# A change to a kernel

A Trainium2 kernel in raw Bass. Each change is traced through the code before it is run; then its result is given, and at the end why.

## The inputs

From the reference program:

~~~python
kernel_name = 'mk_macaron_d2_jaxref_r8_58c84e'
~~~

The reference program's inputs, by name, type and shape:

~~~text
L0_attn_x: float32 [32, 256, 128]
L0_attn_W_qkv: float32 [384, 128]
L0_attn_b_qkv: float32 [384]
L0_ffn_router_w: float32 [128, 8]
L0_ffn_w1: float32 [8, 128, 512]
L0_ffn_b1: float32 [8, 512]
L0_ffn_w2: float32 [8, 512, 128]
L0_ffn_b2: float32 [8, 128]
L0_ffn_gamma: float32 [8, 128]
L0_ffn_beta: float32 [8, 128]
L1_attn_w_q: float32 [128, 1024]
L1_attn_w_k: float32 [128, 1024]
L1_attn_w_v: float32 [128, 1024]
L1_attn_w_o: float32 [1024, 128]
L1_attn_rel_bias_table: float32 [32, 16]
L1_ffn_w_gate: float32 [352, 128]
L1_ffn_w_up: float32 [352, 128]
L1_ffn_w_down: float32 [128, 352]
~~~

## The kernel

This version passes the check below. Parts that the changes do not touch are left out, as marked.

~~~python
from contextlib import ExitStack
import numpy as np
import concourse.bass as bass
import concourse.mybir as mybir
F32 = mybir.dt.float32
F16 = mybir.dt.float16
I32 = mybir.dt.int32
U32 = mybir.dt.uint32
ALU = mybir.AluOpType
ACT = mybir.ActivationFunctionType
AX = mybir.AxisListType
P = 128
D = 128
SEQ = 256
BATCH = 32
TOKENS = BATCH * SEQ
TILES = TOKENS // P
GT = 4
GROUPS = TILES // GT
GN = GT * P
SEQ_TILES = SEQ // P
GROUP_SEQS = GN // SEQ
# ... lines 23 to 25 left out
class Memory:
# ... lines 27 to 38 left out
    def sb(self, name, shape, dtype=F32):
        return self.stack.enter_context(self.nc.sbuf_tensor(self.prefix + name, shape, dtype))
    def ps(self, name, shape, dtype=F32):
        return self.stack.enter_context(self.nc.psum_tensor(self.prefix + name, shape, dtype))
    def sem(self, name):
        self.sems.append(self.stack.enter_context(self.nc.semaphore(self.prefix + name)))
        return self.sems[-1]
class Chain:
    def __init__(self, eng, sem):
        self.eng, self.sem, self.n = eng, sem, 0
# ... lines 49 to 99 left out
def loop_groups(eng, first, last, body):
    if last > first:
        with eng.Fori(first, last) as i:
            body(i)
# ... lines 104 to 111 left out
def decay_attention(nc, name, x_res, ident, wqkv_dram, bqk_dram, bv_dram, decay_dram, combine):
    with ExitStack() as stack:
# ... lines 114 to 122 left out
        val = m.sb("val", [P, GT, D])
# ... lines 124 to 131 left out
        v_ps = m.ps("v_ps", [P, GT, D])
        s_ps = [m.ps(f"s_ps{b}", [P, 512]) for b in range(GROUP_SEQS)]
        o_ps = m.ps("o_ps", [P, GT, D])
# ... lines 135 to 154 left out
        def _(v):
# ... lines 156 to 164 left out
            def values(i):
                v.wait_ge(v_done, i + 1)
                v.tensor_tensor(val[:], v_ps[:], bv[:].unsqueeze(1).to_broadcast([P, GT, D]), ALU.add).then_inc(v_ready, 1)
            def body(i):
                chain.restart()
                for b in range(GROUP_SEQS):
                    v.wait_ge(s_done, i * GROUP_SEQS + (b + 1))
                    v.tensor_tensor(sT[:, b, :], s_ps[b][:, 0:3 * P], decay[:], ALU.mult).then_inc(s_ready, 1)
                if there(i, 3):
                    statistics(i + 3)
                v.wait_ge(o_done, i + 1)
                xg = x_res[:, bass.ds(i * GT, GT), :]
                v.tensor_tensor(xg, o_ps[:], xg, ALU.add).then_inc(o_free, 1)
                if there(i, 1):
                    values(i + 1)
            v.sem_inc(o_free, 1)
# ... lines 181 to 185 left out
            loop_and_peel(v, 0, 3, body)
        @block.scalar
        def _(act):
            def normalise(i):
# ... lines 190 to 192 left out
                for r in range(GT):
                    ins = act.activation(z[:, r:r + 1, :], x_res[:, bass.ds(i * GT + r, 1), :], ACT.Identity,
                                         bias=shift[:, r:r + 1], scale=ln.rstd[:, r:r + 1])
                ins.then_inc(z_ready, 1)
            def turned(i):
                act.wait_ge(z_turned, i + 1)
                act.activation(zT[:], z_ps[:], ACT.Copy).then_inc(zT_ready, 1)
# ... lines 200 to 204 left out
            def body(i):
                if there(i, 1):
                    act.wait_ge(s_done, (i + 1) * GROUP_SEQS)
                    projections(i + 1)
                    act.wait_ge(v_done, i + 2)
                if there(i, 2):
                    turned(i + 2)
                if combine and there(i, 4):
                    combine.weigh_second(act, i + 4)
                if there(i, 3):
                    normalise(i + 3)
# ... lines 216 to 228 left out
            loop_and_peel(act, 0, 4, body)
        @block.tensor
        def _(pe):
# ... lines 232 to 238 left out
            def project(i):
# ... lines 240 to 244 left out
                for r in range(GT):
                    ins = pe.matmul(v_ps[:, r, :], zT[:, r * P:(r + 1) * P], wqkv[:, 2 * D:3 * D], start=True, stop=True)
# ... lines 247 to 255 left out
            def outputs(i):
                pe.wait_ge(v_ready, i + 1)
                pe.wait_ge(o_free, i + 1)
                for b in range(GROUP_SEQS):
                    pe.wait_ge(s_ready, i * GROUP_SEQS + (b + 1))
                    t = b * SEQ_TILES
                    pe.matmul(o_ps[:, t, :], sT[:, b, 0:P], val[:, t, :], start=True, stop=True)
                    pe.matmul(o_ps[:, t + 1, :], sT[:, b, P:2 * P], val[:, t, :], start=True, stop=False)
                    ins = pe.matmul(o_ps[:, t + 1, :], sT[:, b, 2 * P:3 * P], val[:, t + 1, :], start=False, stop=True)
                ins.then_inc(o_done, 1)
            def body(i):
                scores(i)
                if there(i, 1):
                    project(i + 1)
                if there(i, 2):
                    turn(i + 2)
                outputs(i)
# ... lines 273 to 276 left out
            loop_and_peel(pe, 0, 3, body)
EXPERTS = 8
# ... lines 279 to 319 left out
def route_tokens(nc, name, x_res, ident, a, w, dram_rows, scattered, stream):
    with ExitStack() as stack:
# ... lines 322 to 328 left out
        before = m.sb("before", [P, P], F16)
# ... lines 330 to 343 left out
        taken = m.sb("taken", [P, EXPERTS])
# ... lines 345 to 360 left out
        t_ps = [m.ps(f"t_ps{b}", [P, GN]) for b in range(2)]
        r_ps = m.ps("r_ps", [P, STEP, EXPERTS])
        f_ps = m.ps("f_ps", [P, STEP, EXPERTS])
        n_ps = m.ps("n_ps", [P, EXPERTS])
# ... lines 365 to 369 left out
        carried = m.sem("carried")
# ... lines 371 to 374 left out
        def step_pairs(eng, pair, behind_first=None):
# ... lines 376 to 378 left out
            loop_groups(eng, 1, STEPS // 2 - 1, pair)
            pair(STEPS // 2 - 1)
        def behind(j, s, n):
            return not isinstance(j, int) or 0 <= 2 * j + s + n < STEPS
# ... lines 383 to 405 left out
        def _(v):
            chain = Chain(v, link)
            def statistics(i, first):
                if stream and isinstance(i, int) and i % 2 == 0 and i // 2 < STREAM_PARTS:
# ... lines 410 to 415 left out
            def choose(j, s):
# ... lines 417 to 425 left out
                v.tensor_tensor(spread[:, tiles], top[:, :, 1], top[:, :, 0], ALU.subtract).then_inc(spread_ready, 1)
# ... lines 427 to 434 left out
                chain.link(v.tensor_tensor(free[:], f_ps[:], taken[:].unsqueeze(1).to_broadcast([P, STEP, EXPERTS]), ALU.add))
                v.tensor_tensor(taken[:], taken[:], n_ps[:], ALU.add)
# ... lines 437 to 444 left out
            def pair(j):
                chain.restart()
                if stream and not isinstance(j, int):
# ... lines 448 to 453 left out
            def keep_low_w1():
                for e in range(EXPERTS):
                    v.wait_ge(w1_ready, 2 * e + 1)
                    v.scalar_tensor_tensor(w["w1_low"][:, e, :, :], w1[:, e, :, :], W1_SCALE, w["w1_high"][:, e, :, :],
                                           ALU.mult, ALU.subtract).then_inc(w1_ready, 1)
            def tables():
                chain.link(v.tensor_tensor(count[:], taken[:], region_start[:], ALU.subtract))
# ... lines 461 to 469 left out
                chain.link(v.tensor_tensor(rise[:, 1:EXPERTS + 1], offset[:, 1:EXPERTS + 1], offset[:, 0:EXPERTS], ALU.subtract))
# ... lines 471 to 487 left out
            chain.link(v.tensor_copy(taken[:], region_start[:]))
            step_pairs(v, pair, keep_low_w1)
            v.tensor_copy(tail[:], taken[0:1, :]).then_inc(tail_ready, 1)
# ... lines 491 to 495 left out
        def _(act):
            def normalise(j, s):
# ... lines 498 to 501 left out
                for r in range(STEP):
                    ins = act.activation(z[s][:, r:r + 1, 0, 0:D], x_res[:, bass.ds(i * STEP + r, 1), :], ACT.Identity,
                                         bias=shift[:, r:r + 1], scale=ln.rstd[:, r:r + 1])
                ins.then_inc(z_ready, 1)
            def second_copy(s):
                act.activation(z[s][:, :, 1, 0:D], z[s][:, :, 0, 0:D], ACT.Copy).then_inc(z_doubled, 1)
            def turned(i):
                for half in range(2):
                    act.wait_ge(z_turned, i * 2 + (half + 1))
                    act.activation(zT[:, half * GN:(half + 1) * GN], t_ps[half][:], ACT.Copy).then_inc(zT_ready, 1)
# ... lines 512 to 517 left out
            def keep_high_w1():
                act.wait_ge(weights_loaded, 16 * 5)
                for e in range(EXPERTS):
                    if e > 0:
                        act.wait_ge(w1_ready, 2 * e)
                    act.activation(w["w1_high"][:, e, :, :], w1[:, e, :, :], ACT.Copy, scale=W1_SCALE).then_inc(w1_ready, 1)
            step_pairs(act, pair, keep_high_w1)
            act.wait_ge(spread_ready, STEPS)
            act.activation(tanh[:], spread[:], ACT.Tanh, scale=0.5).then_inc(tanh_ready, 1)
# ... lines 527 to 559 left out
        def _(pool):
            def pair(j):
                for s in range(2):
                    pool.wait_ge(target_ready, j * 2 + (s + 1))
                    pool.sem_inc(carried, 1)
                    pool.wait_ge(z_doubled, j * 2 + (s + 1))
                    pool.sem_inc(carried, 1)
# ... lines 567 to 573 left out
def run_experts(nc, name, ident, w, dram_rows, dram_results, returned):
    with ExitStack() as stack:
# ... lines 576 to 588 left out
        t_ps = [m.ps(f"t_ps{b}", [P, BLOCK_ROWS]) for b in range(SET)]
        h_ps = [m.ps(f"h_ps{b}", [P, 2, BLOCK_ROWS]) for b in range(CHUNKS // 2)]
        o_ps = [m.ps(f"o_ps{b}", [P, SET_TILES, D]) for b in range(2)]
        link, z_turned, high_ready, low_ready = m.sem("link"), m.sem("z_turned"), m.sem("high_ready"), m.sem("low_ready")
# ... lines 593 to 597 left out
        carried = m.sem("carried")
# ... lines 599 to 603 left out
        def set_rings(eng, ring, unrolled=1):
            for j in range(unrolled):
                ring(j)
            loop_groups(eng, unrolled, SETS // RING - 1, ring)
            ring(SETS // RING - 1)
        def behind(j, q, n):
            return not isinstance(j, int) or 0 <= RING * j + q + n < SETS
        def early(n, first):
            return isinstance(n, int) and n < first
        def load_values(table, kind, highest):
            _, values = nc.values_load_multi_w_load_instructions(
                table, engines=[kind], min_val=0, max_val=highest,
                skip_runtime_bounds_check_because="counted up from zero in whole blocks and clamped where the table is made")
# ... lines 617 to 625 left out
        def _(sp):
# ... lines 627 to 639 left out
            def ring(j):
                for q in range(RING):
                    n = j * RING + q
                    if behind(j, q, 3):
                        if not early(n, 1):
                            sp.wait_ge(z_turned, n * SET)
                            sp.sem_inc(carried, 1)
                            sp.wait_ge(zb_ready, n)
                            sp.sem_inc(carried, 1)
                            sp.wait_ge(slot_ready, n)
                            sp.sem_inc(carried, 1)
                        load_rows(n + 3, (q + 3) % RING)
                        load_b2(n + 3, (q + 3) % RING)
                    if behind(j, q, 1):
                        if not early(n, 3):
                            sp.wait_ge(result_ready, n - 2)
                            sp.sem_inc(carried, 1)
# ... lines 657 to 714 left out
        def _(act):
            def keep_high(n, b):
# ... lines 717 to 719 left out
                act.activation(zT_high[:, b, :], t_ps[b][:], ACT.Copy, scale=EXPERT_Z_SCALE).then_inc(high_ready, 1)
            def hidden(n, b, e):
                for half in range(HALVES):
                    act.wait_ge(h_done, (n * SET + b) * HALVES + (half + 1))
                    for c in range(half * 2, half * 2 + 2):
                        ins = act.activation(hT[:, b, c, :], h_ps[half][:, c % 2, :], ACT.Gelu, scale=1.0 / (EXPERT_Z_SCALE * W1_SCALE),
# ... lines 726 to 736 left out
            def there_is(j, n):
                return not isinstance(j, int) or 2 * j + n < SETS
# ... lines 739 to 746 left out
            loop_groups(act, 1, SETS // 2 - 1, pair)
            pair(SETS // 2 - 1)
        @block.vector
        def _(v):
            chain = Chain(v, link)
            def keep_low(n, b):
                v.wait_ge(high_ready, n * SET + (b + 1))
                v.scalar_tensor_tensor(zT_low[:, b, :], t_ps[b][:], EXPERT_Z_SCALE, zT_high[:, b, :], ALU.mult, ALU.subtract)\
# ... lines 755 to 771 left out
            def normalise(n, nth, q):
                s = q % 2
                v.wait_ge(affine_loaded[q], nth * SET_LOADS + SET_LOADS)
                for r in range(SET_TILES):
                    at = s * SET_TILES + r
                    ins = v.scalar_tensor_tensor(scaled[s][:, r, :], res[s][:, r, :], ln.mv[:, at, 0:1],
                                                 affine[q][:, r // BLOCK_TILES, GAMMA, :], ALU.subtract, ALU.mult)
# ... lines 779 to 810 left out
        def _(pool):
            def add_b2(n, nth, q):
                pool.wait_ge(z_loaded[q], nth * SET_LOADS + SET_LOADS)
                pool.sem_inc(carried, 1)
                pool.wait_ge(b2_loaded[q], nth * SET_LOADS + SET_LOADS)
                pool.sem_inc(carried, 1)
                if not early(n, RING):
                    pool.wait_ge(o_free, n - (RING - 1))
                    pool.sem_inc(carried, 1)
# ... lines 820 to 823 left out
            def take_slots(n, nth, q):
                if not early(n, RING):
                    pool.wait_ge(returned[q % 2], (nth * (RING // 2) + q // 2 - 1) * SET_RETURNS)
                    pool.sem_inc(carried, 1)
                pool.tensor_copy(slot[q][:], z[q][:, :, D:ROW].bitcast(U32).rearrange("p t o -> p (t o)")).then_inc(slot_ready, 1)
            def give_back(n, q):
                pool.wait_ge(result_ready, n + 1)
                pool.sem_inc(carried, 1)
                pool.wait_ge(slot_ready, n + 1)
                pool.sem_inc(carried, 1)
# ... lines 834 to 852 left out
class Combine:
# ... lines 854 to 858 left out
    def allocate(self, m, groups):
# ... lines 860 to 863 left out
        self.carried = m.sem("carried")
    def load(self, sp, i, first):
        for h in range(self.HALVES):
            if not (isinstance(i, int) and i == 0):
                sp.wait_ge(self.landed[h], i * 16)
                sp.sem_inc(self.carried, 1)
            if h == 0 and first > 0:
                sp.wait_ge(self.added, i - (first - 1))
                sp.sem_inc(self.carried, 1)
# ... lines 873 to 877 left out
    def load_all(self, sp):
        self.load(sp, 0, 0)
        loop_groups(sp, 1, self.groups, lambda i: self.load(sp, i, 0))
        loop_groups(sp, self.groups, GROUPS, lambda i: self.load(sp, i, self.groups))
    def weigh_second(self, act, i, first=0):
        for r in range(GT):
# ... lines 884 to 887 left out
            ins = act.activation(got, got, ACT.Copy, scale=self.gate[:, 1, t])
        ins.then_inc(self.weighted, 1)
    def add(self, v, i, first=0):
# ... lines 891 to 899 left out
        v.sem_inc(self.carried, 1)
# ... lines 901 to 905 left out
        v.sem_inc(self.carried, 1)
# ... lines 907 to 918 left out
class Fp4:
    def __init__(self, mem, name, width):
        self.width, self.blocks = width, width // FP4_BLOCK
        self.peak = mem.sb(name + "_peak", [P, self.blocks])
        self.scale = mem.sb(name + "_scale", [P, self.blocks])
# ... lines 924 to 933 left out
    def scales_of_peaks(self, v, chain):
        chain.link(v.tensor_scalar(self.scale[:], self.peak[:], 1.0 / FP4_MAX, 1e-12, ALU.mult, ALU.max))
        chain.link(v.reciprocal(self.inverse[:], self.scale[:]))
# ... lines 937 to 947 left out
    def round_back(self, eng):
        return eng.tensor_tensor(self.steps[:], self.steps[:], self.power[:], ALU.subtract)
# ... lines 950 to 953 left out
    def rescale(self, eng, out):
        return eng.tensor_tensor(self.blocked(out), self.blocked(self.steps[:]), self.per_block(self.scale[:]), ALU.mult)
class Fp4Stream:
    def __init__(self, mem, name, width, peak):
        self.width, self.blocks, self.peak = width, width // FP4_BLOCK, peak
        self.raised = mem.sb(name + "_raised", [P, self.blocks])
        self.scale = mem.sb(name + "_scale", [P, self.blocks])
# ... lines 961 to 972 left out
    def scales(self, v, floor):
        return v.scalar_tensor_tensor(self.scale[:], self.peak, 1.0 / FP4_MAX, floor[:].to_broadcast([P, self.blocks]),
# ... lines 975 to 982 left out
    def size(self, act, sized, part=0, parts=1):
        at, size = self.width // parts * part, self.width // parts
        return act.activation(sized, self.ratio[:, at:at + size], ACT.Abs, scale=STEP_SCALE)
# ... lines 986 to 988 left out
    def round_back(self, v, sized, part=0, parts=1):
        at, size = self.width // parts * part, self.width // parts
        steps = self.steps[:, at:at + size]
        return v.scalar_tensor_tensor(steps, sized, ROUND, steps, ALU.max, ALU.subtract, reverse1=True)
    def rescale(self, eng, out):
        return eng.tensor_tensor(self.blocked(out), self.blocked(self.steps[:]), self.per_block(self.scale[:], self.blocks), ALU.mult)
class Fp4Weights:
    HALVES = 2 * CHUNK_COUNT * P
    LOADS = 16 * (2 * CHUNK_COUNT + 1)
    def __init__(self, m, w_up_gate, w_down, ident, a):
# ... lines 999 to 1001 left out
        self.t_ps = [m.ps(f"w_ps{n}", [P, CHUNK_COUNT * P]) for n in range(3)]
# ... lines 1003 to 1030 left out
    def keep(self, act):
        act.wait_ge(self.turned, 3)
        for n in range(2):
            act.activation(self.w_up_gate[:, n * INNER:(n + 1) * INNER], self.t_ps[n][:, 0:INNER], ACT.Copy).then_inc(self.kept, 1)
        for c, (_, size) in enumerate(INNER_CHUNKS):
            act.activation(self.w_down[0:size, c, :], self.t_ps[2][0:size, c * P:(c + 1) * P], ACT.Copy).then_inc(self.kept, 1)
        act.wait_ge(self.kept, 2 + CHUNK_COUNT)
def fp4_ffn(nc, name, x_res, ident, w_up_gate, w_down, ln, raw_there, out_dram):
    with ExitStack() as stack:
# ... lines 1040 to 1050 left out
        gate_ps = m.ps("gate_ps", [P, PAIR, 512])
        up_ps = m.ps("up_ps", [P, PAIR, 512])
        t_ps = m.ps("t_ps", [P, GN])
        o_ps = m.ps("o_ps", [P, GT, D])
        size_ps = m.ps("size_ps", [P, PAIR, 512])
# ... lines 1056 to 1067 left out
        stored, carried = m.sem("stored"), m.sem("carried")
        block = stack.enter_context(nc.Block())
        def groups_in_order(eng, body):
            loop_and_peel(eng, 2, 3, body)
        @block.sync
        def _(sp):
            def store(i):
                sp.wait_ge(o_free, i + 2)
                sp.sem_inc(carried, 1)
                sp.dma_start(out_dram[:, bass.ds(i * GT, GT), :], x_res[:, bass.ds(i * GT, GT), :]).then_inc(stored, 16)
            if out_dram is not None:
                loop_groups(sp, 0, GROUPS, store)
                sp.wait_ge(stored, 16 * GROUPS)
        @block.vector
        def _(v):
# ... lines 1083 to 1123 left out
            def body(i):
                chain.restart()
                hidden(i, 0)
                if there(i, -1):
                    h_round(i - 1, 0)
                if there(i, 1):
                    z_round(i + 1)
                if there(i, -1):
                    h_round(i - 1, 1)
                hidden(i, 1)
                h_scales(i)
                if there(i, -2):
                    add_output(i - 2)
                if there(i, 2):
                    z_scales(i + 2)
            v.sem_inc(o_free, 1)
# ... lines 1140 to 1149 left out
            groups_in_order(v, body)
            chain.restart()
            for half in range(HALVES):
                h_round(GROUPS - 1, half)
            add_output(GROUPS - 2)
            add_output(GROUPS - 1)
        @block.gpsimd
        def _(pool):
# ... lines 1158 to 1176 left out
            def body(i):
                if there(i, 1):
                    z_rescale(i + 1)
                if there(i, -1):
                    h_rescale(i - 1)
                h_divide(i)
                if there(i, 2):
                    z_divide(i + 2)
# ... lines 1185 to 1188 left out
            groups_in_order(pool, body)
            h_rescale(GROUPS - 1)
        @block.scalar
        def _(act):
            def normalise(i):
                if there(i, -1):
                    act.wait_ge(z_divided, i)
                for r in range(GT):
                    t = bass.ds(i * GT + r, 1)
                    ins = act.activation(z[:, r * D:(r + 1) * D], x_res[:, t, :].rearrange("p t d -> p (t d)"), ACT.Identity,
                                         bias=shift[:, t], scale=ln.rstd[:, t])
# ... lines 1200 to 1213 left out
            def z_turn(i):
# ... lines 1215 to 1217 left out
                act.activation(zqT[:], t_ps[:], ACT.Copy).then_inc(zqT_ready, 1)
# ... lines 1219 to 1223 left out
            def h_turn(i, r):
                act.wait_ge(h_turned, i * GT + (r + 1))
                act.activation(hqT[r % 2][:], t_ps[:, 0:CHUNK_COUNT * P].rearrange("p (c t) -> p c t", t=P),
                               ACT.Copy).then_inc(hqT_ready, 1)
            def finish(i):
                if not isinstance(i, int) or i >= 2:
                    h_turn(i - 2, 0)
                h_size(i - 1, 1)
            def body(i):
                if there(i, -1):
                    finish(i)
                gates(i, 1)
                if there(i, -2):
                    h_turn(i - 2, 1)
                if there(i, -1):
                    h_size(i - 1, 2)
                if there(i, 1):
                    z_size(i + 1)
                if there(i, -1):
                    h_size(i - 1, 3)
                if there(i, -2):
                    h_turn(i - 2, 2)
                if there(i, 2):
                    normalise(i + 2)
                if there(i, -2):
                    h_turn(i - 2, 3)
                if there(i, 1):
                    z_turn(i + 1)
                    gates(i + 1, 0)
                h_size(i, 0)
# ... lines 1254 to 1260 left out
            groups_in_order(act, body)
            last = GROUPS - 1
            finish(GROUPS)
# ... lines 1264 to 1271 left out
        def _(pe):
# ... lines 1273 to 1281 left out
            def project(ps, done, half, n):
                for q in range(PAIR):
                    r = half * PAIR + q
                    ins = pe.matmul(ps[:, q, 0:INNER], zqT[:, r * P:(r + 1) * P], w_up_gate[:, n * INNER:(n + 1) * INNER],
# ... lines 1286 to 1296 left out
            def h_turn(i, r):
                if r == 0:
# ... lines 1299 to 1301 left out
                    else:
                        pe.wait_ge(zqT_ready, GROUPS)
# ... lines 1304 to 1317 left out
            def body(i):
                ahead, behind = there(i, 1), there(i, -1)
                if ahead:
                    z_turn(i + 1)
                    project_gate(i + 1, 0)
                    project_up(i + 1, 0)
                if behind:
                    h_turn(i - 1, 0)
                if ahead:
                    project_gate(i + 1, 1)
                if behind:
                    h_turn(i - 1, 1)
                    down(i - 1, 0)
                if ahead:
                    project_up(i + 1, 1)
                if behind:
                    h_turn(i - 1, 2)
                    down(i - 1, 1)
                    h_turn(i - 1, 3)
                    down(i - 1, 2)
                    down(i - 1, 3)
# ... lines 1339 to 1343 left out
            groups_in_order(pe, body)
            last = GROUPS - 1
# ... lines 1346 to 1350 left out
HEADS = 16
# ... lines 1352 to 1355 left out
QUAD = 4
QUADS = HEADS // QUAD
PROBS = 4
Z_SCALE = 2.0 ** 8
A_SCALE = 2.0 ** 4
QK_SCALE = 2.0 ** 5
B_SCALE = 2.0 ** 4
VALUE_SCALE = 2.0 ** 4
PROB_SCALE = 2.0 ** 15
SCORE_SCALE = QK_SCALE * QK_SCALE
QUAD_PAIRS = QUAD // 2
Q, K, V = range(3)
FIRST_BANK = ((Q, 0), (Q, 1), (V, 0), (V, 2))
SECOND_BANK = ((K, 0), (K, 1), (V, 1), (V, 3))
UNITS = GROUP_SEQS * QUAD
GROUP_UNITS = QUADS * UNITS
DISTANCES = 2 * SEQ
class PositionBias:
    def __init__(self, nc, m, bias, a):
# ... lines 1375 to 1379 left out
        self.reversed = m.sb("reversed", [P, SEQ_TILES, HEADS, SEQ])
        self.vec_ps = m.ps("vec_ps", [P, DISTANCES])
# ... lines 1382 to 1386 left out
    def skew(self, sp):
# ... lines 1388 to 1390 left out
        for t in range(SEQ_TILES):
# ... lines 1392 to 1396 left out
    def keep(self, act):
        act.wait_ge(self.picked, 1)
        act.activation(self.vec[:], self.vec_ps[0:HEADS, :], ACT.Copy).then_inc(self.kept, 1)
    def turn_round(self, act):
        act.wait_ge(self.skewed, 16 * SEQ_TILES)
        for t in range(SEQ_TILES):
            act.activation(self.bias[:, t, :, :], self.reversed[:, t, :, ::-1], ACT.Copy, scale=SCORE_SCALE).then_inc(self.bias_ready, 1)
        act.wait_ge(self.bias_ready, SEQ_TILES)
def combine_and_prepare(nc, name, x_res, ident, bias, w_up_gate, w_down, norms, combine, a):
    with ExitStack() as stack:
# ... lines 1407 to 1410 left out
        if combine:
            combine.allocate(m, GROUPS // 2)
# ... lines 1413 to 1422 left out
        def _(act):
# ... lines 1424 to 1427 left out
            def weigh_groups(first, last, base):
                loop_groups(act, first, last, lambda i: combine.weigh_second(act, i, base))
            if combine:
                combine.weigh_second(act, 0)
                weigh_groups(1, GROUPS // 2, 0)
            position.turn_round(act)
            weights.keep(act)
            if combine:
                weigh_groups(GROUPS // 2, GROUPS, GROUPS // 2)
        @block.vector
        def _(v):
# ... lines 1439 to 1444 left out
            if combine:
                complete(0)
                loop_groups(v, 1, GROUPS // 2, complete)
            weights.quantise(v, chain)
            if combine:
                loop_groups(v, GROUPS // 2, GROUPS, lambda i: complete(i, GROUPS // 2))
def bias_attention(nc, name, x_res, ident, bias, norms, a):
    with ExitStack() as stack:
# ... lines 1453 to 1458 left out
        b_high = m.sb("b_high", [P, HEADS, D], F16)
        b_low = m.sb("b_low", [P, HEADS, D], F16)
        z = m.sb("z", [P, GT, D])
        shift = m.sb("shift", [P, TILES])
        zT = m.sb("zT", [P, 2, GN], F16)
        keyT = m.sb("keyT", [P, 2, GN], F16)
        qkT = [m.sb(f"qkT{b}", [P, 2, 2, QUAD_PAIRS, GN], F16) for b in range(2)]
# ... lines 1466 to 1471 stand in the diff
        total = [m.sb(f"total{b}", [P, SEQ_TILES]) for b in range(PROBS)]
        inverse = [m.sb(f"inverse{b}", [P, SEQ_TILES]) for b in range(PROBS)]
        probT = [m.sb(f"probT{b}", [P, 2, SEQ_TILES, SEQ], F16) for b in range(2)]
        outT = [m.sb(f"outT{b}", [P, SEQ]) for b in range(GROUP_SEQS)]
        s_ps = [m.ps(f"s_ps{b}", [P, SEQ_TILES, SEQ]) for b in range(2)]
        t_ps = [m.ps(f"t_ps{b}", [P, SEQ_TILES, SEQ]) for b in range(2)]
        o_ps = [m.ps(f"o_ps{b}", [P, 2, SEQ]) for b in range(GROUP_SEQS)]
        act_ps = m.ps("act_ps", [P, 512])
        v_ps = m.ps("v_ps", [P, QUAD * D])
        loaded, link = m.sem("loaded"), m.sem("link")
        stats_ready, z_ready, act_done, act_taken = m.sem("stats_ready"), m.sem("z_ready"), m.sem("act_done"), m.sem("act_taken")
        v_done, v_high, v_taken = m.sem("v_done"), m.sem("v_high"), m.sem("v_taken")
        s_done, max_ready, prob_ready = m.sem("s_done"), m.sem("max_ready"), m.sem("prob_ready")
        turned, probT_high, probT_low = m.sem("turned"), m.sem("probT_high"), m.sem("probT_low")
        exp_ready, inverse_ready = m.sem("exp_ready"), m.sem("inverse_ready")
        o_done, o_kept, o_turned, o_added = ([m.sem(f"{key}{b}") for b in range(GROUP_SEQS)]
                                             for key in ("o_done", "o_kept", "o_turned", "o_added"))
        qk_split, b_done, b_kept = m.sem("qk_split"), m.sem("b_done"), m.sem("b_kept")
        moved = [[m.sem(f"{key}_moved{pair}") for pair in range(QUAD_PAIRS)] for key in ("q", "k")]
# ... lines 1491 to 1496 stand in the diff
        Z_BEHIND, Z_UNIT = (2, 0), 2 * UNITS + 1
        OUT_SCALE = 1.0 / (PROB_SCALE * VALUE_SCALE)
        HIGH, LOW = range(2)
        def kept(g, part, use):
            of, n = use
            return (val[g % 2][:, part, n, :], VALUE_SCALE / (Z_SCALE * B_SCALE)) if of == V else \
                (qkT[g % 2][:, part, of, n, :], QK_SCALE / (Z_SCALE * A_SCALE))
        def last_group(i):
            return isinstance(i, int) and i == GROUPS - 1
        def g_use(i, g, n):
            return i * ACT_USES + (ACT_LEAD + g * QUAD + n + (1 if (g, n) > Z_BEHIND and not last_group(i) else 0))
        def z_use(i):
            return i * ACT_USES + (ACT_LEAD + Z_BEHIND[0] * QUAD + Z_BEHIND[1] + 1)
        def first_group(i):
            return isinstance(i, int) and i == 0
        def g_ready(i, g, n):
            if g > 0:
                return g_use(i, g - 1, n) + 1
            return ACT_LEAD if first_group(i) else g_use(i - 1, QUADS - 1, n) + 1
        def v_number(i, g, n):
            return i * (QUADS * GT) + (g * GT + n)
        def z_number(i):
            return 1 if first_group(i) else z_use(i - 1) + 1
        def g_number(i, g, n):
            if g > 0:
                return g_use(i, g - 1, n) + 1
            return 2 + n if first_group(i) else g_use(i - 1, QUADS - 1, n) + 1
        def a_heads(n):
            first = n // 2 * 2 * QUAD + n % 2
            return slice(first, n // 2 * 2 * QUAD + 2 * QUAD, 2)
        def a_bank(n):
            return (s_ps + t_ps)[n][:].rearrange("p t (h d) -> p (t h) d", d=D)
        def quad_of(k):
            return k // UNITS
# ... lines 1531 to 1536 left out
        def follows(i, g):
            return (i, g + 1) if g + 1 < QUADS else (i + 1, 0)
        def early(i, k, n):
            return isinstance(i, int) and i * GROUP_UNITS + k < n
        def v_slot_behind(i, k, first, ahead):
            g, j = quad_of(k), k % UNITS
            if j - 1 in V_SLOTS:
                return (*follows(i, g), V_SLOTS.index(j - 1)) if g + 1 < QUADS or ahead else None
# ... lines 1545 to 1548 left out
        def _(sp):
# ... lines 1550 to 1559 left out
            def move_queries(pair, g):
                for h, own, other in halves():
                    for part, to in ((HIGH, own), (LOW, other)):
# ... lines 1563 to 1567 left out
            def stack_quad(i, g):
                if not (first_group(i) and g < 2):
                    sp.wait_ge(s_done, i * GROUP_UNITS + (g - 1) * UNITS)
                    sp.sem_inc(carried, 1)
                for pair in range(QUAD_PAIRS):
                    sp.wait_ge(act_taken, g_ready(i, g, pair))
                    sp.sem_inc(carried, 1)
                    move_queries(pair, g)
                    sp.wait_ge(v_taken, v_number(i, g, pair) + 1)
                    sp.sem_inc(carried, 1)
                    move_keys(pair, g)
            def group(i, ahead):
                keep_keys(i)
                for g in range(1, QUADS):
                    stack_quad(i, g)
                if ahead:
# ... lines 1584 to 1586 left out
            loop_groups(sp, 1, GROUPS - 1, lambda i: group(i, True))
            group(GROUPS - 1, False)
        @block.vector
        def _(v):
            chain = Chain(v, link)
            def statistics_behind(i):
                v.wait_ge(o_added[1], i + 1)
                v.sem_inc(max_begun, 1)
                norms.raw(v, i * GT, GT, x_res)
            def biased_max(i, k):
                h = quad_of(k) * QUAD + k % QUAD
# ... lines 1598 to 1600 left out
                v.sem_inc(max_begun, 1)
                for t in range(SEQ_TILES):
                    ins = v.tensor_tensor_reduce(neg[k % 2][:, t, :], s_ps[k % 2][:, t, :], bias[:, t, h, :], -1.0 / SCORE_SCALE, HUGE,
                                                 ALU.add, ALU.min, neg_max[k % 2][:, t:t + 1])
                ins.then_inc(max_ready, 1)
            def invert(i, k):
                v.wait_ge(exp_ready, i * GROUP_UNITS + (k + 1))
                v.reciprocal(inverse[k % PROBS][:], total[k % PROBS][:]).then_inc(inverse_ready, 1)
            def keep_low_probT(i, k):
                v.wait_ge(probT_high, i * GROUP_UNITS + (k + 1))
# ... lines 1611 to 1616 stand in the diff
            def keep_low_z(i):
                v.wait_ge(high_ready, z_number(i))
# ... lines 1619 to 1624 stand in the diff
            def add_output(i, b):
                v.wait_ge(o_turned[b], i + 1)
                xs = x_res[:, bass.ds(i * GT + b * SEQ_TILES, SEQ_TILES), :]
                v.tensor_tensor(xs, o_ps[b][:, 1, :].rearrange("p (t d) -> p t d", d=D), xs, ALU.add).then_inc(o_added[b], 1)
            def body(i, first, ahead):
                for k in range(GROUP_UNITS):
                    g, j = quad_of(k), k % UNITS
                    has_next = g + 1 < QUADS or ahead
                    if k == Z_UNIT + 1 and ahead:
                        keep_low_z(i + 1)
                    before = unit_before(i, k, 1)
                    if before:
                        keep_low_probT(*before)
                    if k + 1 < GROUP_UNITS or ahead:
                        invert(*unit_behind(i, k, 1))
                    if j - 1 in G_SLOTS and has_next:
                        keep_low_first(*follows(i, g), G_SLOTS.index(j - 1))
                    slot = v_slot_behind(i, k, first, ahead)
                    if slot:
                        keep_low_second(*slot)
                    if k + 3 < GROUP_UNITS or ahead:
                        biased_max(*unit_behind(i, k, 3))
                    if k == 0 and not first:
                        add_output(i - 1, 0)
                    if k == 4 and not first:
                        add_output(i - 1, 1)
                    if k == 5 and not first:
                        statistics_behind(i - 1)
            chain.restart()
            for n in range(QUADS):
                norms.raw(v, n * (TILES // QUADS), TILES // QUADS, x_res)
            for of in (Q, K):
                v.wait_ge(qk_split, 2 * of + 1)
                v.scalar_tensor_tensor(wqk_low[:, of], wqk[:, of], A_SCALE, wqk_high[:, of], ALU.mult, ALU.subtract).then_inc(qk_split, 1)
# ... lines 1659 to 1661 left out
            for n in range(QUADS):
                v.wait_ge(b_kept, 2 * n + 1)
                v.scalar_tensor_tensor(b_low[:, a_heads(n), :], a_bank(n), B_SCALE, b_high[:, a_heads(n), :], ALU.mult, ALU.subtract).then_inc(b_kept, 1)
            keep_low_z(0)
            for n in range(QUAD):
# ... lines 1667 to 1671 left out
            body(0, True, True)
            loop_groups(v, 1, GROUPS - 1, lambda i: body(i, False, True))
            body(GROUPS - 1, False, False)
            last = GROUPS - 1
# ... lines 1676 to 1680 left out
        def _(act):
            def normalise(i):
                for r in range(GT):
                    t = bass.ds(i * GT + r, 1)
                    ins = act.activation(z[:, r:r + 1, :], x_res[:, t, :], ACT.Identity, bias=shift[:, t], scale=norms.rstd[:, t])
                ins.then_inc(z_ready, 1)
            def exponent(i, k):
# ... lines 1688 to 1690 left out
                for t in range(SEQ_TILES):
                    ins = act.activation(prob[k % PROBS][:, t, :], neg[k % 2][:, t, :], ACT.Exp, bias=neg_max[k % 2][:, t:t + 1],
                                         scale=-1.0, accum_out=total[k % PROBS][:, t:t + 1])
                ins.then_inc(exp_ready, 1)
            def keep_high_probT(i, k):
                act.wait_ge(turned, i * GROUP_UNITS + (k + 1))
                act.activation(probT[k % 2][:, 0, :, :], t_ps[k % 2][:], ACT.Copy, scale=PROB_SCALE).then_inc(probT_high, 1)
# ... lines 1698 to 1709 stand in the diff
                act.wait_ge(o_done[b], i + 1)
                if not first_group(i):
                    act.wait_ge(o_turned[b], i)
                act.activation(outT[b][:], o_ps[b][:, 0, :], ACT.Copy, scale=OUT_SCALE).then_inc(o_kept[b], 1)
            def body(i, first, ahead):
                for k in range(GROUP_UNITS):
                    g, j = quad_of(k), k % UNITS
                    has_next = g + 1 < QUADS or ahead
                    if k == Z_UNIT + 1 and ahead:
                        take_high_z(z_use(i))
                    before = unit_before(i, k, 1)
                    if before:
# ... lines 1722 to 1728 stand in the diff
                    if k == 2 and not first:
                        keep_output(i - 1, 1)
                    if k == GROUP_UNITS - 2:
                        keep_output(i, 0)
                    if k + 2 < GROUP_UNITS or ahead:
                        exponent(*unit_behind(i, k, 2))
                    if k == Z_UNIT - 5 and ahead:
                        normalise(i + 1)
            act.preload_act_table_set("exp_and_others")
            act.wait_ge(loaded, 64)
            for of in (Q, K):
                if of > 0:
                    act.wait_ge(qk_split, 2 * of)
                act.activation(wqk_high[:, of], wqk[:, of], ACT.Copy, scale=A_SCALE).then_inc(qk_split, 1)
            act.wait_ge(stats_ready, 1)
            normalise(0)
            for n in range(QUADS):
                act.wait_ge(b_done, n + 1)
                if n > 0:
                    act.wait_ge(b_kept, 2 * n)
# ... lines 1749 to 1755 stand in the diff
            body(0, True, True)
            loop_groups(act, 1, GROUPS - 1, lambda i: body(i, False, True))
            body(GROUPS - 1, False, False)
            last = GROUPS - 1
            keep_high_probT(last, GROUP_UNITS - 1)
            keep_output(last, 1)
        @block.gpsimd
        def _(pool):
            def normalise(i, k):
                pool.wait_ge(inverse_ready, i * GROUP_UNITS + (k + 1))
# ... lines 1766 to 1779 stand in the diff
                pe.wait_ge(z_ready, i + 1)
                if not (isinstance(i, int) and i == 0):
                    pe.wait_ge(act_taken, number)
                for r in range(GT):
                    ins = pe.transpose(act_ps[:, r * P:(r + 1) * P], z[:, r, :], ident[:])
                ins.then_inc(act_done, 1)
            def three_passes(out, lhsT, rhs, start=True, stop=True):
# ... lines 1787 to 1789 left out
            def project(out, g, use):
                src = zT if g <= 1 else keyT
                of, n = use
                if of == V:
                    toks, heads = slice(n * P, (n + 1) * P), slice(g * QUAD, (g + 1) * QUAD)
# ... lines 1795 to 1798 left out
            def project_first(i, g, n, number):
                pe.wait_ge(act_taken, number)
                if g == 2 and n == 0:
                    pe.wait_ge(key_ready, i * 16 + 16)
                project(act_ps[:], g, FIRST_BANK[n]).then_inc(act_done, 1)
            def project_second(i, g, n):
                number = v_number(i, g, n)
                if not (isinstance(number, int) and number == 0):
                    pe.wait_ge(v_taken, number)
                project(v_ps[:], g, SECOND_BANK[n]).then_inc(v_done, 1)
            def scores(i, k):
                g, b, hd = quad_of(k), k % UNITS // QUAD, k % QUAD
                pair = hd // 2
                if b == 0 and hd % 2 == 0:
                    for of in (Q, K):
                        pe.wait_ge(moved[of][pair], (i * QUADS + (g + 1)) * 64)
# ... lines 1815 to 1817 left out
                for t in range(SEQ_TILES):
                    rows = slice(b * SEQ + t * P, b * SEQ + (t + 1) * P)
                    queries = q_stack[g % 2][:, hd, rows]
                    pe.matmul(s_ps[k % 2][:, t, :], queries, k_stack[g % 2][:, HIGH, hd, toks], start=True, stop=False)
                    ins = pe.matmul(s_ps[k % 2][:, t, :], queries, k_stack[g % 2][:, LOW, hd, toks], start=False, stop=True)
                ins.then_inc(s_done, 1)
            def turn_prob(i, k):
                pe.wait_ge(prob_ready, i * GROUP_UNITS + (k + 1))
                if not early(i, k, 2):
                    pe.wait_ge(probT_low, i * GROUP_UNITS + (k - 1))
                for t in range(SEQ_TILES):
                    for c in range(SEQ_TILES):
                        ins = pe.transpose(t_ps[k % 2][:, c, t * P:(t + 1) * P], prob[k % PROBS][:, t, c * P:(c + 1) * P], ident[:])
                ins.then_inc(turned, 1)
            def outputs(i, k):
# ... lines 1833 to 1840 stand in the diff
                cols = slice(hd * D, (hd + 1) * D)
                for c in range(SEQ_TILES):
                    r = b * SEQ_TILES + c
                    ins = three_passes(o_ps[b][:, 0, :], (val[g % 2][:, 0, r, cols], val[g % 2][:, 1, r, cols]),
                                       (probT[k % 2][:, 0, c, :], probT[k % 2][:, 1, c, :]),
                                       start=first and c == 0, stop=last and c == SEQ_TILES - 1)
                if last:
                    ins.then_inc(o_done[b], 1)
            def turn_output(i, b):
                pe.wait_ge(o_kept[b], i + 1)
                for t in range(SEQ_TILES):
                    ins = pe.transpose(o_ps[b][:, 1, t * D:(t + 1) * D], outT[b][:, t * P:(t + 1) * P], ident[:])
                ins.then_inc(o_turned[b], 1)
            def body(i, first, ahead):
                for k in range(GROUP_UNITS):
                    g, j = quad_of(k), k % UNITS
                    has_next = g + 1 < QUADS or ahead
                    if k + 3 < GROUP_UNITS or ahead:
                        scores(*unit_behind(i, k, 3))
                    before = unit_before(i, k, 2)
                    if before:
                        outputs(*before)
                    turn_prob(i, k)
                    if j in G_SLOTS and has_next:
                        n = G_SLOTS.index(j)
                        project_first(i, (g + 1) % QUADS, n, g_use(i, g, n))
                    if j in V_SLOTS and has_next:
                        project_second(*follows(i, g), V_SLOTS.index(j))
                    if k == Z_UNIT and ahead:
                        turn_z(i + 1, z_use(i))
                    if k == 3 and not first:
                        turn_output(i - 1, 1)
                    if k == GROUP_UNITS - 1:
                        turn_output(i, 0)
            pe.wait_ge(loaded, 64)
            for n in range(QUADS):
# ... lines 1877 to 1882 left out
            pe.wait_ge(b_kept, 2 * QUADS)
            for n in range(QUAD):
# ... lines 1885 to 1888 left out
            body(0, True, True)
            loop_groups(pe, 1, GROUPS - 1, lambda i: body(i, False, True))
            body(GROUPS - 1, False, False)
            last = GROUPS - 1
# ... lines 1893 to 1912 left out
def build(nc, a, out):
    x_dram = a["x"].rearrange("(t p) d -> p t d", p=P)
    out_dram = out.rearrange("(t p) d -> p t d", p=P)
    with ExitStack() as stack:
# ... lines 1917 to 1926 left out
        bias = m.sb("bias", [P, SEQ_TILES, HEADS, SEQ])
# ... lines 1928 to 2002 left out
~~~

## The check

Each version is built for the chip and then run in the instruction-level simulator with its race detector on. The run must end, and the outputs must be finite and agree with the reference within bounds. A version can fail by a data race, a semaphore race, a deadlock, NaN or inf, wrong values, a read of memory that it has not written, or a refusal by the build. The simulator fills memory that was never written with NaN and refuses most reads of bytes that still belong to an earlier tile.

## Change 1, to the kernel above

~~~diff
--- before.py
+++ after.py
@@ -1466,6 +1466,7 @@
         q_stack = [m.sb(f"q_stack{b}", [P, QUAD, GN], F16) for b in range(2)]
         k_stack = [m.sb(f"k_stack{b}", [P, 2, QUAD, GN], F16) for b in range(2)]
         val = [m.sb(f"val{b}", [P, 2, GT, QUAD * D], F16) for b in range(2)]
+        whole = [m.sb(f"whole{b}", [P, QUAD * D]) for b in range(2)]
         neg = [m.sb(f"neg{b}", [P, SEQ_TILES, SEQ]) for b in range(2)]
         neg_max = [m.sb(f"neg_max{b}", [P, SEQ_TILES]) for b in range(2)]
         prob = [m.sb(f"prob{b}", [P, SEQ_TILES, SEQ]) for b in range(PROBS)]
@@ -1491,6 +1492,7 @@
         carried = m.sem("carried")
         high_ready, key_ready = m.sem("high_ready"), m.sem("key_ready")
         max_begun = m.sem("max_begun")
+        value_high, value_ready = m.sem("value_high"), m.sem("value_ready")
         block = stack.enter_context(nc.Block())
         G_SLOTS, V_SLOTS = (0, 2, 4, 6), (1, 3, 5, 7)
         ACT_LEAD, ACT_USES = 1 + QUAD, HEADS + 1
@@ -1611,6 +1613,8 @@
                 v.scalar_tensor_tensor(probT[k % 2][:, 1, :, :], t_ps[k % 2][:], PROB_SCALE, probT[k % 2][:, 0, :, :],
                                        ALU.mult, ALU.subtract).then_inc(probT_low, 1)
             def keep_low_second(i, g, n):
+                if SECOND_BANK[n][0] == V:
+                    return
                 v.wait_ge(v_high, v_number(i, g, n) + 1)
                 (high, scale), (low, _) = (kept(g, part, SECOND_BANK[n]) for part in (HIGH, LOW))
                 v.scalar_tensor_tensor(low, v_ps[:], scale, high, ALU.mult, ALU.subtract).then_inc(v_taken, 1)
@@ -1619,6 +1623,8 @@
                 v.scalar_tensor_tensor(zT[:, 1, :], act_ps[:], Z_SCALE, zT[:, 0, :], ALU.mult, ALU.subtract)\
                     .then_inc(act_taken, 1)
             def keep_low_first(i, g, n):
+                if FIRST_BANK[n][0] == V:
+                    return
                 v.wait_ge(high_ready, g_number(i, g, n))
                 (high, scale), (low, _) = (kept(g, part, FIRST_BANK[n]) for part in (HIGH, LOW))
                 v.scalar_tensor_tensor(low, act_ps[:], scale, high, ALU.mult, ALU.subtract).then_inc(act_taken, 1)
@@ -1698,12 +1704,22 @@
             def take_high_z(number):
                 act.wait_ge(act_done, number + 1)
                 act.activation(zT[:, 0, :], act_ps[:], ACT.Copy, scale=Z_SCALE).then_inc(high_ready, 1)
-            def take_high_first(g, n, number):
+            def take_value(i, g, tile, ps, taken, taken_halves):
+                number = (i * QUADS + g) * GT + tile
+                if not (isinstance(number, int) and number < 2):
+                    act.wait_ge(value_ready, number - 1)
+                act.activation(whole[tile % 2][:], ps[:], ACT.Copy, scale=VALUE_SCALE / (Z_SCALE * B_SCALE)).then_inc(taken, 1)
+                act.sem_inc(taken_halves, 1)
+            def take_high_first(i, g, n, number):
                 act.wait_ge(act_done, number + 1)
+                if FIRST_BANK[n][0] == V:
+                    return take_value(i, g, FIRST_BANK[n][1], act_ps, act_taken, high_ready)
                 high, scale = kept(g, HIGH, FIRST_BANK[n])
                 act.activation(high, act_ps[:], ACT.Copy, scale=scale).then_inc(high_ready, 1)
             def take_high_second(i, g, n):
                 act.wait_ge(v_done, v_number(i, g, n) + 1)
+                if SECOND_BANK[n][0] == V:
+                    return take_value(i, g, SECOND_BANK[n][1], v_ps, v_taken, v_high)
                 high, scale = kept(g, HIGH, SECOND_BANK[n])
                 act.activation(high, v_ps[:], ACT.Copy, scale=scale).then_inc(v_high, 1)
             def keep_output(i, b):
@@ -1722,7 +1738,7 @@
                         keep_high_probT(*before)
                     if j - 1 in G_SLOTS and has_next:
                         n = G_SLOTS.index(j - 1)
-                        take_high_first((g + 1) % QUADS, n, g_use(i, g, n))
+                        take_high_first(*follows(i, g), n, g_use(i, g, n))
                     slot = v_slot_behind(i, k, first, ahead)
                     if slot:
                         take_high_second(*slot)
@@ -1749,7 +1765,7 @@
                 act.activation(b_high[:, a_heads(n), :], a_bank(n), ACT.Copy, scale=B_SCALE).then_inc(b_kept, 1)
             take_high_z(0)
             for n in range(QUAD):
-                take_high_first(0, n, 1 + n)
+                take_high_first(0, 0, n, 1 + n)
                 take_high_second(0, 0, n)
             exponent(0, 0)
             exponent(0, 1)
@@ -1766,14 +1782,32 @@
                 pool.tensor_tensor(prob[k % PROBS][:], prob[k % PROBS][:],
                                    inverse[k % PROBS][:].unsqueeze(2).to_broadcast([P, SEQ_TILES, SEQ]), ALU.mult)\
                     .then_inc(prob_ready, 1)
-            def body(i, ahead):
+            def halve_value(i, g, tile):
+                number = (i * QUADS + g) * GT + tile
+                if tile % 2 == 0:
+                    pool.wait_ge(act_taken, g_ready(i, g, 2 + tile // 2))
+                else:
+                    pool.wait_ge(v_taken, v_number(i, g, 2 + tile // 2) + 1)
+                pool.sem_inc(carried, 1)
+                pool.tensor_copy(val[g % 2][:, HIGH, tile, :], whole[tile % 2][:]).then_inc(value_high, 1)
+                pool.wait_ge(value_high, number + 1)
+                pool.tensor_tensor(val[g % 2][:, LOW, tile, :], whole[tile % 2][:], val[g % 2][:, HIGH, tile, :], ALU.subtract)\
+                    .then_inc(value_ready, 1)
+            def body(i, first, ahead):
                 for k in range(GROUP_UNITS):
+                    g, j = quad_of(k), k % UNITS
                     if k + 1 < GROUP_UNITS or ahead:
                         normalise(*unit_behind(i, k, 1))
+                    if j > QUAD and (g + 1 < QUADS or ahead):
+                        halve_value(*follows(i, g), j - QUAD - 1)
+                    if j == 0 and not (first and g == 0):
+                        halve_value(i, g, GT - 1)
+            for tile in range(GT):
+                halve_value(0, 0, tile)
             normalise(0, 0)
-            body(0, True)
-            loop_groups(pool, 1, GROUPS - 1, lambda i: body(i, True))
-            body(GROUPS - 1, False)
+            body(0, True, True)
+            loop_groups(pool, 1, GROUPS - 1, lambda i: body(i, False, True))
+            body(GROUPS - 1, False, False)
         @block.tensor
         def _(pe):
             def turn_z(i, number):
@@ -1833,8 +1867,7 @@
                 g, b, hd = quad_of(k), k % UNITS // QUAD, k % QUAD
                 first, last = g == 0 and hd == 0, g == QUADS - 1 and hd == QUAD - 1
                 if hd == 0:
-                    pe.wait_ge(act_taken, g_ready(i, g, 2 + b))
-                    pe.wait_ge(v_taken, v_number(i, g, 2 + b) + 1)
+                    pe.wait_ge(value_ready, (i * QUADS + g) * GT + (b * SEQ_TILES + SEQ_TILES))
                 if first and not first_group(i):
                     pe.wait_ge(o_added[b], i)
                 pe.wait_ge(probT_low, i * GROUP_UNITS + (k + 1))
~~~

### Trace

1. Hunks in order.
- `whole`: two new F32 [P, 512] SBUF tiles, 2048 bytes per partition each.
- `value_high, value_ready`: two new semaphores.
- `keep_low_second`, `keep_low_first`: return at once for V entries, so VectorE no longer writes `val` low.
- `take_value`: ScalarE evacuates `act_ps` or `v_ps` into `whole[tile % 2]`, increments `act_taken`/`v_taken` on completion, then `sem_inc`s `high_ready`/`v_high`.
- `take_high_first` gains `i`; both call sites change.
- GpSimd: `halve_value` writes `val` HIGH and LOW; `body` gains `first`, and a four-tile prologue is added.
- PE `outputs`: waits on `act_taken` and `v_taken` become one wait on `value_ready`.

2. Space and operands. Growth is 4096 bytes per partition. Weight allocations are left out, so the total cannot be formed. No PSUM is added. `whole[...][:]` and `ps[:]` are both [P, 512], and `val[g % 2][:, HIGH, tile, :]` is also [P, 512]. GpSimd touches only `whole` and `val`, both SBUF, as the Trainium skill's PSUM page requires. The ScalarE output is F32 in SBUF. The copy casts F32 to F16, and the subtract takes F32 and F16 into F16. It is elementwise, with no accumulation. The printed parts show no operand rule broken.

3. Tile mapping. FIRST_BANK n=2,3 are V tiles 0 and 2; SECOND_BANK n=2,3 are V tiles 1 and 3. `halve_value` uses `2 + tile // 2`: tile 0 gives n=2 on `act_taken`, tile 2 gives n=3; tile 1 gives n=2 on `v_taken`, tile 3 gives n=3. All match. The prologue takes n=2 first (V0), second (V1), then n=3 first (V2), second (V3), so numbering is 0, 1, 2, 3.

4. Do the counts survive? `act_taken` keeps one increment per use: VectorE for z and Q, ScalarE for V. At the start z is 1, Q0 2, Q1 3, V0 4, V2 5, and ACT_LEAD = 5. `g_ready(0,0,n)` returns 5 for every n in the first group, so the pool's tile 0 would wait for 5, which comes only after V2 is taken.
ScalarE's V2 take is number 2: `act.wait_ge(value_ready, number - 1)` needs `value_ready` >= 1. That is produced only by the pool's LOW for tile 0.

5. Can V2 be taken before tile 0 is halved? The pool prologue begins `halve_value(0, 0, 0)`: number 0, tile % 2 == 0, so `pool.wait_ge(act_taken, g_ready(0, 0, 2))`. `g_ready`: g = 0 is not > 0, and `first_group(0)` is true, so it returns ACT_LEAD = 1 + QUAD = 5.
Increments of `act_taken` by then: `keep_low_z(0)` gives 1; Q0 and Q1 through `keep_low_first` give 2 and 3; V0 through `take_value` with number 0 (no wait) gives 4. The fifth is the V2 activation, from `take_high_first(0, 0, 3, 4)`. It goes to `take_value(0, 0, 2, act_ps, ...)`, number = 2, not < 2, so ScalarE stops at `act.wait_ge(value_ready, 1)`.
`value_ready` has only one incrementer, the LOW subtract in `halve_value`, behind the pool's wait for 5. ScalarE waits for the pool and the pool waits for ScalarE.

6. Could another increment of `act_taken` supply the fifth? VectorE's later increments come from `keep_low_first` of the next quad and `keep_low_z` of the next group. These need `high_ready` from ScalarE activations that follow the blocked one. PE does not increment `act_taken`. The left-out VectorE prologue lines 1667 to 1671 begin in the loop `for n in range(QUAD)`, and the use count fixes one increment per use: PE's first use in the body waits for `g_use(0, 0, 0)` = 0 + 5 + 0 = 5, which agrees with five lead uses in total. An extra one would upset the numbering. ScalarE's own order is V0, V1 (number 1, no wait), then V2 blocked. The cycle closes with every printed incrementer accounted for.

7. Steady state. For g > 0, `g_ready` is `g_use(i, g - 1, n) + 1`, exact per n. For (0,1), tile 0 waits for `g_use(0,0,2) + 1` = 8, which the V0 activation itself makes. V2 of that quad is number 6 and waits for `value_ready` >= 5, given by tile 0 as number 4. No cycle there. For (1,0), `g_use(0,3,2) + 1` is 5+12+2+1+1 = 21, also exact. Only the first group's shortcut is coarse.
Previously ACT_LEAD was harmless: SP and PE waited for the whole lead and nothing in the lead depended on them.

8. Remaining places. `high_ready` and `v_high` still rise once per use. Before a V `sem_inc`, the wait on `act_done` or `v_done` implies PE saw the prior taken count, so the earlier increment has landed. The `val` write-after-read holds: outputs of the old quad's unit 7 are issued at j=1, ahead of the slot-4 projection, and the Trainium skill's TensorE page says matmuls complete in program order. The `value_high` wait covers the HIGH-to-LOW read. The PE threshold for b=0 is 2 tiles, for b=1 it is 4, both correct.

9. Weighing. The cycle in step 5 is met in the lead, before any group body runs, and depends on no timing: the pool needs `act_taken` 5 and ScalarE needs `value_ready` 1 first. Nothing else in the change outranks it. The run is expected to stop with ScalarE and GpSimd waiting on each other, with PE, VectorE and SP following.

Verdict before the run: it deadlocks (chance of passing: 3 in 100).

### Result

The version deadlocked.

~~~text
DeadlockException: Deadlock detected!
simulate(): machine quiescent with 6 timeline(s) still parked — deadlock:
  Core 0: PL waits for ACT, ACT waits for PL.
  The program has branches, so an instruction said to be still to come may never run.
  Core 0: PL is stuck at I-25413 (EventSemaphore, just before kernel.py:1792): p5_act_taken (Sem113) is 4 and must be >= 5. ACT I-24278 (Activation, kernel.py:1711) would add 1, but ACT is stuck at it; 46 more instructions would add to it.
  Core 0: ACT is stuck at I-24278 (Activation, kernel.py:1711): p5_value_ready (Sem170) is 0 and must be >= 1. PL I-25416 (TensorTensor, kernel.py:1794) would add 1, but comes 2 instructions after I-25413, where PL is stuck; 47 more instructions would add to it.
  Core 0: SP is stuck at I-22513 (EventSemaphore, just before kernel.py:1565): p5_act_taken (Sem113) is 4 and must be >= 5. ACT I-24278 (Activation, kernel.py:1711) would add 1, but ACT is stuck at it; 46 more instructions would add to it.
  Core 0: PE is stuck at I-26069 (EventSemaphore, just before kernel.py:1855): p5_q_moved0 (Sem133) is 0 and must be >= 64. SP I-22514 (DMACopy, kernel.py:1565) would add 16, but comes 1 instruction after I-22513, where SP is stuck; 47 more instructions would add to it.
  Core 0: DVE is stuck at I-23067 (EventSemaphore, just before kernel.py:1605): p5_s_done (Sem109) is 0 and must be >= 1. PE I-26073 (Matmult, kernel.py:1856) would add 1, but comes 4 instructions after I-26069, where PE is stuck; 95 more instructions would add to it.
~~~

## Trying a fix

Step 5 found this cycle. PL's `p5_act_taken` is 4 and needs 5, the `ACT_LEAD` that `g_ready(0, 0, 2)` returns; ACT, whose V2 activation would make it 5, needs `p5_value_ready` 1. Tile 0 must wait only for its own take: `g_number(0, 0, 2)` is 4.

~~~diff
--- before.py
+++ after.py
@@ -1786,5 +1786,5 @@
                 number = (i * QUADS + g) * GT + tile
                 if tile % 2 == 0:
-                    pool.wait_ge(act_taken, g_ready(i, g, 2 + tile // 2))
+                    pool.wait_ge(act_taken, g_number(i, g, 2 + tile // 2))
                 else:
                     pool.wait_ge(v_taken, v_number(i, g, 2 + tile // 2) + 1)
~~~

`g_number` gives 4 and 5 for tiles 0 and 2 of the lead and equals `g_ready` everywhere else. Tile 0 can then raise `value_ready` to 1 and release V2. The fifth `act_taken` increment follows GpSimd's wait for 4 through `value_ready`, so that wait stays exact. The `v_taken` thresholds 3 and 4 are already exact. No space or count is added. The remaining risk is a race or deadlock in the group bodies that the lead had hidden; it seems small. Chance of passing: 87 in 100.

The patched version passed the check.

The pass confirms that the lead cycle is gone and that the group bodies bring no second fault that the check finds. The patch cures the fault: only tile 0's threshold in the lead changes, from 5 to 4, and tile 2 still waits for 5. No overlap and no part of the change is given up. SP's `stack_quad` keeps `g_ready`, which needs no mending, since no lead take waits on it. The patched version was not run on a chip.

## Why change 1 failed

A wait must not require an increment whose producer itself waits, directly or through others, for something that the waiter does only after that wait; the code's own waits give this rule. Before the change, in the printed code, the whole-lead threshold taken from `g_ready` held back only SP's `stack_quad` and PE's `outputs`, and no printed lead take waits on that work. The two-slot `whole` buffer made the lead's V2 take depend on the reader of V0. Both waits are real semaphore waits, so a chip would hang too (not run).

The trace in hindsight. The verdict was right. Step 5 decided it, with step 4's count of five lead increments. One sentence of step 7 is false as written: it says that nothing in the lead depended on SP and PE, but the lead takes wait on PE's `act_done` and `v_done`. What holds is that they did not depend on the work behind the whole-lead threshold, and the verdict does not rest on it. Step 6 leaned partly on left-out VectorE prologue lines, inferring one increment per use; the message's value of 4, with the V2 activation able to add the next, supports that inference. The patched version's pass agrees with steps 7 and 8, which found no fault in the later quads or in the reuse of `val`. It also closes the space total that step 2 could not form. The trace named no second fault.

To carry over. When a change adds a consumer that frees a small ring of buffers, check each reused threshold in the prologue: one that counts the whole lead may include an increment whose producer waits for work that the consumer does only after that same wait.
